# A change to a kernel

A Trainium2 kernel in raw Bass. Each change is traced through the code before it is run; then its result is given, and at the end why.

## The inputs

The reference program's inputs, by name, type and shape:

~~~text
x: float32 [4, 512, 512]
ctx_2048: float32 [4, 64, 512]
mask_BxS2_ik0: int32 [4, 64]
L0_xattn_Wq: float32 [512, 512]
L0_xattn_bq: float32 [512]
L0_xattn_Wk: float32 [512, 512]
L0_xattn_bk: float32 [512]
L0_xattn_Wv: float32 [512, 512]
L0_xattn_bv: float32 [512]
L0_xattn_Wo: float32 [512, 512]
L0_xattn_bo: float32 [512]
L0_xattn_ln_gamma: float32 [512]
L0_xattn_ln_beta: float32 [512]
L0_xattn_residual_scale: float32 []
L0_ffn_router_w: float32 [8, 512]
L0_ffn_down_w: float32 [8, 16, 512]
L0_ffn_up_w: float32 [8, 512, 16]
~~~

## The kernel

This version passes the check below. Parts that the changes do not touch are left out, as marked.

~~~python
from contextlib import ExitStack
import numpy as np
import concourse.bass as bass
from concourse import mybir
ALU = mybir.AluOpType
ACT = mybir.ActivationFunctionType
AX = mybir.AxisListType
F32 = mybir.dt.float32
F32R = mybir.dt.float32r
I32 = mybir.dt.int32
U8 = mybir.dt.uint8
P = 128
NH = 16
E = 8
EPS = 1e-5
RES_SCALE_MAX = 0.3
CLIP = 50.0
LIM = 10000.0
WARM = 14
FLT_MAX = float(np.finfo(np.float32).max)
FLT_MIN = float(np.finfo(np.float32).tiny)
RING_R = (
    "K0 K1 K2 K3 V0 V1 Q00 Q01 Q02 Q03 S00 S01 S02 S03 S04 S05 S06 S07 Q10 Q11 Q12 Q13 S10 S11 S12 S13 "
    "S14 S15 S16 S17 W00 W01 W02 Q20 W03 Q21 Q22 Q23 W10 W11 W12 W13 S20 S21 S22 S23 Q30 Q31 S24 S25 S26 "
    "S27 Q32 Q33 S30 S31 S32 S33 S34 S35 S36 S37 W20 W21 W22 W23 W30 W31 U00 W32 U01 U02 U03 W33 U10 U11 "
    "U12 U13 U20 U21 U22 U23 U30 U31 U32 U33")
RING_T = (
    "h00 h01 h02 h03 h10 h11 h12 h13 h20 h21 h22 h23 h30 h31 h32 h33 n00 n01 n02 n03 n10 n11 a00 n12 n13 "
    "a01 n20 n21 a10 n22 n23 n30 n31 a11 a20 n32 n33 a21 a30 a31")
RING_V = (
    "m0 s00 s01 v00 v01 v02 v03 s10 s11 v10 v11 v12 v13 f00 f01 s20 v20 v21 s21 v22 v23 f02 s30 s31 v30 "
    "v31 f03 f10 f11 v32 v33 f12 f13 f20 f21 f22 f23 f30 f31 f32 f33")
class Ring:
    def __init__(self, banks, uses, apart={}):
        self.banks = banks
        self.apart = apart
        self.all = uses.split()
    def kind(self, use):
        return self.apart.get(use[0], "")
    def bank(self, use):
        return self.all.index(use) % self.banks
    def count(self, use, every=False):
        kinds = ("", "Q") if every else (self.kind(use),)
        return sum(self.kind(u) in kinds for u in self.all[:self.all.index(use) + 1])
    def freed(self, use):
        at = self.all.index(use) - self.banks
        return None if at < 0 else (self.kind(self.all[at]), self.count(self.all[at]))
def build(nc, x, ctx_t, mask_t, wq_t, bq, wk_t, bk, wv_t, bv, wo_t, bo, gamma, beta, rs, router_t, down_t, up_t, out):
    B, S, H = x.shape
    T = ctx_t.shape[1] // B
    HD = H // NH
    EI = up_t.shape[0]
    EXP_I = EI // E
    KC = H // P
    NT = S // P
    NP = NH // 2
    FW = EI + E
    SCALE = 1.0 / float(np.sqrt(HD))
    EXP_HI = float(np.exp(np.float64(CLIP)))
    EXP_LO = float(np.exp(np.float64(-CLIP)))
    ONE = 1.0 + 1e-8
    assert T * 2 == P and H % P == 0 and S == NT * P and HD == 32 and NT == 4 and EI == P
    ring_r = Ring(4, RING_R, apart={"S": "S", "U": "U", "Q": "Q", "K": "Q"})
    ring_t = Ring(2, RING_T)
    ring_v = Ring(2, RING_V)
    stack = ExitStack()
    with stack:
        def sb(name, shape, dt=F32):
            return stack.enter_context(nc.sbuf_tensor(name, shape, dt))
        def sem(name):
            return stack.enter_context(nc.semaphore(name))
        def split(name, shape):
            return sb(name + "_hi", shape, F32R), sb(name + "_lo", shape, F32R)
        xs = sb("xs", [P, B * NT, H])
        stage = sb("stage", [P, 2 * KC, H])
        wq_raw, probs = stage[:, 0:KC, :], stage[:, :, :]
        wv_raw, wo_raw = xs[:, 2 * NT:2 * NT + KC, :], xs[:, 3 * NT:3 * NT + KC, :]
        wk = sb("wk", [P, KC, H])
        hs = sb("hs", [P, KC, H])
        cen, att = hs, wk
        ctx_sb = stage[:, KC:KC + 2, :].rearrange("p a n -> p (a n)").rearrange("p (k n) -> p k n", k=KC)
        wq_hi, wq_lo = split("wq", [P, KC, H])
        wo_hi, wo_lo = split("wo", [P, KC, H])
        dr_raw = sb("dr_raw", [P, KC, FW])
        dr_flat = dr_raw[:, :, :].rearrange("p k n -> p (k n)")
        ctx_words = KC * B * T // 4
        ctx_notnan, ctx_finite = (
            dr_flat[:, i * ctx_words:(i + 1) * ctx_words].bitcast(U8).rearrange("p (k n) -> p k n", k=KC)
            for i in range(2))
        dr_hl = sb("dr_hl", [P, KC, 2, FW], F32R)
        dr_hi, dr_lo = dr_hl[:, :, 0, :], dr_hl[:, :, 1, :]
        up_hi, up_lo = split("up", [EI, H])
        compare = sb("compare", [P, 4, NT * E * E])
        ctx_clean = compare[:, :, :]
        k_sb = sb("k_sb", [P, KC, B * T])
        v_sb = sb("v_sb", [P, B, 2, P])
        sum_ones = sb("sum_ones", [P, NT, 4, 2 * NT])
        q_sb = sb("q_sb", [P, KC, S])
        hst_hi, hst_lo = split("hst", [P, NT, KC, P])
        attt_hi, attt_lo = split("attt", [P, NT, KC, P])
        x1t_hi, x1t_lo = split("x1t", [P, NT, KC, P])
        hidden = sb("hidden", [P, NT * (EI + FW + EI)])
        hid_tanh = hidden[:, 0:NT * EI].rearrange("p (t n) -> p t n", t=NT)
        hid_lg = hidden[:, NT * EI:NT * (EI + FW)].rearrange("p (t n) -> p t n", t=NT)
        hid, lg = hid_lg[:, :, 0:EI], hid_lg[:, :, EI:FW]
        hid_out = hidden[:, NT * (EI + FW):]
        hidg = hid_out.rearrange("p (t n) -> p t n", t=NT)
        bv_bc, up_raw = hidden[:, 0:H], hidden[:, H:2 * H]
        ctx_lim = hidden[:, 0:KC * B * T].rearrange("p (k n) -> p k n", k=KC)
        hidt_hi, hidt_lo = split("hidt", [EI, NT, P])
        ident = sb("ident", [P, P])
        least = sb("least", [P, E, E])
        ones_k = sb("ones_k", [P, P], F32R)
        ones_f = sb("ones_f", [P, P])
        bo_raw = hid_out[0:33, :]
        bo_hl = sb("bo_hl", [P, H], F32R)
        bo_hi32 = hidt_hi[0:33, :, :].rearrange("p t n -> p (t n)")
        gamma_bc = sb("gamma_bc", [P, H])
        gamma_rs = gamma_bc
        beta_bc = sb("beta_bc", [P, H])
        bq_sb = sb("bq_sb", [P, KC])
        bk_sb = sb("bk_sb", [P, KC])
        rs_raw = sb("rs_raw", [P, 1])
# ... lines 124 to 143 left out
        n_rstd = sb("n_rstd", [P, NT])
        average = sb("average", [P, P])
        rz = sb("rz", [P, 2, P])
        lmax = sb("lmax", [P, NT])
# ... lines 148 to 155 left out
        def banks(name, n):
            return [stack.enter_context(nc.psum_tensor(f"{name}{i}", [P, 512], F32)) for i in range(n)]
        ps_r4 = stack.enter_context(nc.psum_tensor("ps_r", [P, 4 * 512], F32))
        ps_r = [ps_r4[:, 512 * k:512 * (k + 1)] for k in range(4)]
        ps_t, ps_v = banks("ps_t", 2), banks("ps_v", 2)
        x0_in, x0b_in, x1_in, x2_in, x3_in, ctx_in, ctxb_in, wq_in, wk_in, wkb_in, wv_in, wo_in, ffn_in = [
            sem(n) for n in ("x0_in", "x0b_in", "x1_in", "x2_in", "x3_in", "ctx_in", "ctxb_in", "wq_in", "wk_in", "wkb_in", "wv_in", "wo_in",
# ... lines 163 to 189 left out
        n_sq_ok, n_ve_ok, n_rstd_ok, x1t_hi_ok = sem("n_sq_ok"), sem("n_ve_ok"), sem("n_rstd_ok"), sem("x1t_hi_ok")
        w_st_ok, w_mv_ok, wo_mid_ok, bo_mid_ok = sem("w_st_ok"), sem("w_mv_ok"), sem("wo_mid_ok"), sem("bo_mid_ok")
        tanh_ok, cross_ok, lmax_ok, lsub_ok, lexp_ok = (
            sem("tanh_ok"), sem("cross_ok"), sem("lmax_ok"), sem("lsub_ok"), sem("lexp_ok"))
# ... lines 194 to 196 left out
        scratch = nc.dram_tensor("rz_scratch", [2, P, P], F32, kind="Internal").ap()
        block = stack.enter_context(nc.Block())
        def wide(w):
            return w.rearrange("(k p) n -> p k n", p=P)
        x_tiles = x.rearrange("b (t p) h -> p (b t) h", p=P)
        out_tiles = out.rearrange("b (t p) h -> p (b t) h", p=P)
        def rows(v, n):
            return v.rearrange("(a h) -> a h", a=1).broadcast_to([n, H])
        @block.sync
        def _(sp):
# ... lines 207 to 230 left out
            def load(b):
                if b == 2:
                    sp.wait_ge(mm_full, ring_r.count("V1", every=True))
                else:
                    sp.wait_ge(wo_lo_ok, KC)
                sp.dma_start(xs[:, b * NT:(b + 1) * NT, :], x_tiles[:, b * NT:(b + 1) * NT, :]
                             ).then_inc((x2_in, x3_in)[b - 2], 16)
            def spread(b, g):
                sp.wait_ge(v_free, ring_v.count(f"s{b}{g}"))
                if b:
                    sp.wait_ge(spread_ok, 64 * (2 * b + g - 1))
                sp.dma_start(scratch[g, :, :], rz[:, g, :]).then_inc(rz_out, 16)
                if b:
                    sp.wait_ge(attt_lo_ok, KC * (b - 1) + 2 * g + 2)
                sp.wait_ge(rz_out, 16 * (2 * b + g + 1))
                for i in range(4):
                    of_head = scratch[g, HD * i:HD * i + 2 * NT, :].rearrange("(a r) m -> a (r m)", a=1)
                    sp.dma_start(att[HD * i:HD * (i + 1), 2 * g:2 * g + 2, :].rearrange("p j n -> p (j n)"),
                                 of_head.broadcast_to([HD, 2 * S])).then_inc(spread_ok, 16)
            def store(b, t):
                sp.wait_ge(u_free, ring_r.count(f"U{b}{t}"))
                sp.dma_start(out_tiles[:, bass.ds(NT * b + t, 1), :],
                             xs[:, bass.ds(NT * b + t, 1), :]).then_inc(stored, 16)
# ... lines 254 to 281 left out
        def _(pe):
            def passes(dst, pairs, start=True, stop=True, late=()):
                n = len(pairs)
                for i, (w, m) in enumerate(pairs):
                    last = pe.matmul(dst, w, m, start=start and i == 0, stop=stop and i == n - 1)
                return last
            def take(use):
                freed = ring_r.freed(use)
                if freed:
                    pe.wait_ge(mm_freed[freed[0]], freed[1])
                return ring_r.bank(use)
            def take_one(ring, use, free):
                freed = ring.freed(use)
                if freed:
                    pe.wait_ge(free, freed[1])
                return ring.bank(use)
            def transposes(use, src):
                bank = ps_t[take_one(ring_t, use, t_free)]
                for c in range(len(src)):
                    mmi = pe.transpose(bank[:, c * P:(c + 1) * P], src[c], ident[:, :])
                mmi.then_inc(t_full, 1)
            def chunks(buffer, t):
                return [buffer[:, t, c * P:(c + 1) * P] for c in range(KC)]
            def hs_transpose(b, t):
                pe.wait_ge(hs_ok, NT * b + t + 1)
                transposes(f"h{b}{t}", chunks(hs, t))
            def query(b, m):
                k = take(f"Q{b}{m}")
                if m == 0:
                    pe.wait_ge(hst_hi_ok, NT * b + NT)
                cols = slice(m * P, (m + 1) * P)
                first = [(w[:, c, cols], hst_hi[:, :, c, :]) for c in range(KC) for w in (wq_hi, wq_lo)]
                passes(ps_r[k][:, :], first, stop=False)
                if m == 0:
                    pe.wait_ge(t_free, ring_t.count(f"h{b}3"))
                passes(ps_r[k][:, :], [(wq_hi[:, c, cols], hst_lo[:, :, c, :]) for c in range(KC)], start=False
                       ).then_inc(mm_full, 1)
            def keys(c):
                for m in range(KC):
                    bank = ps_r[ring_r.bank(f"K{m}")]
                    mmi = pe.matmul(bank[:, 0:B * T], wk[:, c, m * P:(m + 1) * P], ctx_clean[:, c, :],
                                    start=c == 0, stop=c == KC - 1)
                    if c == KC - 1:
                        mmi.then_inc(mm_full, 1)
            def values(j, half):
                k = take(f"V{j}")
                pe.wait_ge(wv_in, 16)
                mmi = passes(ps_r[k][:, :], [(ctx_clean[:, c, j * P:(j + 1) * P], wv_raw[:, c, :])
                                             for c in (2 * half, 2 * half + 1)], start=half == 0, stop=half == 1)
                if half == 1:
                    mmi.then_inc(mm_full, 1)
            def scores(b, r):
                pe.wait_ge(q_ok, ring_r.count(f"Q{b}{2 * r + 1}"))
                out = [ps_r[take(f"S{b}{4 * r + i}")] for i in range(4)]
                for j in range(2):
                    c = 2 * r + j
                    for i in range(4):
                        rows_in = slice(HD * i, HD * (i + 1))
                        mmi = pe.matmul(out[i][j * T:(j + 1) * T, :], k_sb[rows_in, c, b * T:(b + 1) * T],
                                        q_sb[rows_in, c, :], start=True, stop=True)
                        if j == 1 and i % 2 == 1:
                            mmi.then_inc(s_full, 1)
            def sums(b, g):
                k = take_one(ring_v, f"s{b}{g}", v_free)
                if b == 0:
                    pe.wait_ge(sum_ones_ok, 2 * NT)
                pe.wait_ge(probs_ok, KC * b + 2 * g + 2)
                for n in range(NT):
                    for i in range(4):
                        mmi = pe.matmul(ps_v[k][HD * i:HD * (i + 1), 0:P],
                                        sum_ones[:, n, :, :].rearrange("p a m -> p (a m)"),
                                        probs[:, 4 * g + i, n * P:(n + 1) * P], start=n == 0, stop=n == NT - 1)
                mmi.then_inc(v_full, 1)
            def weigh(b, g):
                bank = [ps_v[take_one(ring_v, f"v{b}{2 * g + j}", v_free)] for j in range(2)]
                if b == 0:
                    pe.wait_ge(mm_free, ring_r.count("V1"))
                for i in range(4):
                    for j in range(2):
                        rows_in = slice(T * j, T * (j + 1))
                        mmi = pe.matmul(bank[j][HD * i:HD * (i + 1), :], v_sb[rows_in, b, g, HD * i:HD * (i + 1)],
                                        probs[rows_in, 4 * g + i, :], start=True, stop=True)
                        if i == 3:
                            mmi.then_inc(v_full, 1)
            def project(b, t):
                if (b, t) == (0, 0):
                    pe.wait_ge(wo_hi_ok, KC)
                    pe.wait_ge(wo_lo_ok, KC)
                    pe.wait_ge(bo_step, 3)
                    pe.wait_ge(ones_ok, 1)
                pe.wait_ge(attt_hi_ok, KC * (b + 1))
                k = take(f"W{b}{t}")
                first = [(ones_k[:, :], bo_hl[:, :])]
                first += [(attt_hi[:, t, c, :], w[:, c, :]) for c in range(KC) for w in (wo_hi, wo_lo)]
                passes(ps_r[k][:, :], first, stop=False)
                pe.wait_ge(attt_lo_ok, KC * (b + 1))
                passes(ps_r[k][:, :], [(attt_lo[:, t, c, :], wo_hi[:, c, :]) for c in range(KC)], start=False
                       ).then_inc(mm_full, 1)
            def x1_transpose(b, t):
                pe.wait_ge(x1_ok, NT * b + t + 1)
                transposes(f"n{b}{t}", chunks(xs, NT * b + t))
            def expert_means():
                k = take_one(ring_v, "m0", v_free)
                pe.wait_ge(average_ok, 1)
                pe.wait_ge(ffn_in, 48)
                passes(ps_v[k][:, 0:FW], [(average[:, :], dr_raw[:, c, :]) for c in range(KC)]).then_inc(v_full, 1)
            def down(b, t):
                if (b, t) == (0, 0):
                    pe.wait_ge(ffn_hi_ok, 2)
                    pe.wait_ge(ffn_lo_ok, 2)
                k = take_one(ring_v, f"f{b}{t}", v_free)
                pe.wait_ge(x1t_hi_ok, NT * b + t + 1)
                both, cross = ps_v[k][:, 0:2 * FW], ps_v[k][:, FW:2 * FW]
                for c in range(KC):
                    pe.matmul(both, x1t_hi[:, t, c, :], dr_hl[:, c, :, :].rearrange("p a n -> p (a n)"),
                              start=c == 0, stop=False)
                pe.wait_ge(t_free, ring_t.count(f"n{b}{t}"))
                for c in range(KC):
                    mmi = pe.matmul(cross, x1t_lo[:, t, c, :], dr_hi[:, c, :], start=False, stop=c == KC - 1)
                mmi.then_inc(v_full, 1)
            def hid_transpose(b, j):
                pe.wait_ge(hidg_ok, 2 * b + j + 1)
                transposes(f"a{b}{j}", [hidg[:, 2 * j + i, :] for i in range(2)])
            def up(b, t):
                j = t // 2
                if t % 2 == 0:
                    pe.wait_ge(hidt_hi_ok, 2 * b + j + 1)
                k = take(f"U{b}{t}")
                passes(ps_r[k][:, :], [(hidt_hi[:, t, :], up_hi[:, :]), (hidt_hi[:, t, :], up_lo[:, :])], stop=False)
                if t % 2 == 0:
                    pe.wait_ge(t_free, ring_t.count(f"a{b}{j}"))
                passes(ps_r[k][:, :], [(hidt_lo[:, t, :], up_hi[:, :])], start=False).then_inc(u_full, 1)
            pe.wait_ge(average_ok, 1)
            for _ in range(WARM):
                pe.matmul(ps_r[3][:, 0:P], average[:, :], average[:, :], start=True, stop=True)
            for c in range(KC):
                pe.wait_ge(ctx_ok, c + 1)
                pe.wait_ge(wk_in if c < 2 else wkb_in, 16)
                keys(c)
            values(0, 0)
            values(0, 1)
            pe.wait_ge(ident_ok, 1)
            hs_transpose(0, 0)
            hs_transpose(0, 1)
            values(1, 0)
            hs_transpose(0, 2)
            hs_transpose(0, 3)
            values(1, 1)
            pe.wait_ge(wq_hi_ok, KC)
            pe.wait_ge(wq_lo_ok, KC)
            query(0, 0)
            query(0, 1)
            expert_means()
            query(0, 2)
            query(0, 3)
            hs_transpose(1, 0)
            scores(0, 0)
            hs_transpose(1, 1)
            hs_transpose(1, 2)
            scores(0, 1)
            sums(0, 0)
            hs_transpose(1, 3)
            query(1, 0)
            query(1, 1)
            query(1, 2)
            query(1, 3)
            sums(0, 1)
            hs_transpose(2, 0)
            weigh(0, 0)
            scores(1, 0)
            hs_transpose(2, 1)
            hs_transpose(2, 2)
            weigh(0, 1)
            scores(1, 1)
            hs_transpose(2, 3)
            sums(1, 0)
            project(0, 0)
            project(0, 1)
            project(0, 2)
            sums(1, 1)
            query(2, 0)
            project(0, 3)
            query(2, 1)
            weigh(1, 0)
            query(2, 2)
            weigh(1, 1)
            query(2, 3)
            hs_transpose(3, 0)
            hs_transpose(3, 1)
            project(1, 0)
            project(1, 1)
            hs_transpose(3, 2)
            project(1, 2)
            hs_transpose(3, 3)
            project(1, 3)
            x1_transpose(0, 0)
            x1_transpose(0, 1)
            down(0, 0)
            x1_transpose(0, 2)
            scores(2, 0)
            down(0, 1)
            query(3, 0)
            sums(2, 0)
            query(3, 1)
            weigh(2, 0)
            scores(2, 1)
            x1_transpose(0, 3)
            query(3, 2)
            sums(2, 1)
            query(3, 3)
            weigh(2, 1)
            scores(3, 0)
            x1_transpose(1, 0)
            x1_transpose(1, 1)
            scores(3, 1)
            down(0, 2)
            sums(3, 0)
            project(2, 0)
            project(2, 1)
            project(2, 2)
            sums(3, 1)
            project(2, 3)
            weigh(3, 0)
            hid_transpose(0, 0)
            x1_transpose(1, 2)
            down(0, 3)
            down(1, 0)
            down(1, 1)
            weigh(3, 1)
            project(3, 0)
            project(3, 1)
            x1_transpose(1, 3)
            hid_transpose(0, 1)
            down(1, 2)
            down(1, 3)
            x1_transpose(2, 0)
            up(0, 0)
            project(3, 2)
            up(0, 1)
            x1_transpose(2, 1)
            hid_transpose(1, 0)
            down(2, 0)
            up(0, 2)
            x1_transpose(2, 2)
            down(2, 1)
            x1_transpose(2, 3)
            x1_transpose(3, 0)
            x1_transpose(3, 1)
            up(0, 3)
            project(3, 3)
            hid_transpose(1, 1)
            down(2, 2)
            down(2, 3)
            up(1, 0)
            up(1, 1)
            hid_transpose(2, 0)
            down(3, 0)
            down(3, 1)
            up(1, 2)
            x1_transpose(3, 2)
            up(1, 3)
            x1_transpose(3, 3)
            hid_transpose(2, 1)
            down(3, 2)
            down(3, 3)
            up(2, 0)
            up(2, 1)
            hid_transpose(3, 0)
            up(2, 2)
            up(2, 3)
            hid_transpose(3, 1)
            up(3, 0)
            up(3, 1)
            up(3, 2)
            up(3, 3)
        @block.scalar
        def _(act):
            def hi(use, dst, done):
                act.wait_ge(t_full, ring_t.count(use))
                c = dst.shape[1]
                act.copy(dst, ps_t[ring_t.bank(use)][:, 0:c * P].rearrange("p (c n) -> p c n", c=c)
                         ).then_inc(done, 1)
            def hs_norm(b, t):
                if b == 0:
                    act.wait_ge(ln_rstd_ok, 3 * (t // 2) + 3)
                else:
                    act.wait_ge(ln_rstd_ok, 6 + 3 * b)
                    act.wait_ge(t_full, ring_t.count(f"h{b - 1}{t}"))
                if b == 3:
                    act.wait_ge(n_sq_ok, t + 1)
                tile = NT * b + t
                act.activation(hs[:, t, :], xs[:, bass.ds(tile, 1), :], ACT.Identity,
                               bias=ln_bias[:, bass.ds(tile, 1)], scale=ln_rstd[:, bass.ds(tile, 1)]
                               ).then_inc(hs_ok, 1)
            def query_out(b, m):
                act.wait_ge(mm_full, ring_r.count(f"Q{b}{m}", every=True))
                act.activation(q_sb[:, m, :], ps_r[ring_r.bank(f"Q{b}{m}")][:, :], ACT.Identity,
                               bias=bq_sb[:, m:m + 1]).then_inc(q_ok, 1)
            def key_out(m):
                act.wait_ge(mm_full, ring_r.count(f"K{m}", every=True))
                act.activation(k_sb[:, m, :], ps_r[ring_r.bank(f"K{m}")][:, 0:B * T], ACT.Identity,
                               bias=bk_sb[:, m:m + 1]).then_inc(q_ok, 1)
            def exp_scores(b, c):
                k = ring_r.bank(f"S{b}{2 * c}")
                act.wait_ge(s_full, KC * b + c + 1)
                act.activation(probs[:, 2 * c:2 * c + 2, :],
                               ps_r4[:, 512 * k:512 * (k + 2)].rearrange("p (c n) -> p c n", c=2), ACT.Exp, scale=SCALE
                               ).then_inc(exp_ok, 2)
            def hs_hi(b, t):
                hi(f"h{b}{t}", hst_hi[:, t, :, :], hst_hi_ok)
            def att_hi(b, c):
                act.wait_ge(v_free, ring_v.count(f"v{b}{c}"))
                act.copy(attt_hi[:, :, c, :], att[:, c, :].rearrange("p (t n) -> p t n", t=NT)).then_inc(attt_hi_ok, 1)
            def x1_hi(b, t):
                hi(f"n{b}{t}", x1t_hi[:, t, :, :], x1t_hi_ok)
            def hid_hi(b, j):
                hi(f"a{b}{j}", hidt_hi[:, 2 * j:2 * j + 2, :], hidt_hi_ok)
            def hidden_tanh(b, j):
                act.wait_ge(v_free, ring_v.count(f"f{b}{2 * j + 1}"))
                act.activation(hid_tanh[:, 2 * j:2 * j + 2, :], hid[:, 2 * j:2 * j + 2, :], ACT.Tanh, scale=0.5
                               ).then_inc(tanh_ok, 1)
            def exp_logits(b, j):
                act.wait_ge(lsub_ok, 2 * b + j + 1)
                act.activation(lexp[:, 2 * j:2 * j + 2, :], lsub[:, 2 * j:2 * j + 2, :], ACT.Exp).then_inc(lexp_ok, 1)
            def cross(b, t):
                act.wait_ge(v_full, ring_v.count(f"f{b}{t}"))
                act.wait_ge(n_rstd_ok, NT * b + t + 1)
                act.activation(hid_lg[:, t, :], ps_v[ring_v.bank(f"f{b}{t}")][:, FW:2 * FW], ACT.Identity,
                               scale=n_rstd[:, t:t + 1]).then_inc(cross_ok, 1)
            def projected_squares(b, t):
                n = NT * b + t + 1
                act.wait_ge(mm_full, ring_r.count(f"W{b}{t}", every=True))
                if b:
                    act.wait_ge(d_ve_ok, n - NT)
                    act.wait_ge(n_sq_ok, n - NT)
                act.activation(cen[:, t, :], ps_r[ring_r.bank(f"W{b}{t}")][:, :], ACT.Square,
                               accum_out=d_sq[:, t:t + 1]).then_inc(d_sq_ok, 1)
            def x1_squares(b, t):
                n = NT * b + t + 1
                act.wait_ge(x1_ok, n)
                if b:
                    act.wait_ge(n_ve_ok, n - NT)
                act.activation(cen[:, t, :], xs[:, bass.ds(NT * b + t, 1), :], ACT.Square, bias=n_sum[:, t:t + 1],
                               scale=-float(H), accum_out=n_sq[:, t:t + 1]).then_inc(n_sq_ok, 1)
            def up_high():
                act.wait_ge(ffn_in, 48)
                act.copy(up_hi[:, :], up_raw[:, :]).then_inc(ffn_hi_ok, 1)
            def experts_high():
                act.wait_ge(v_free, ring_v.count("m0"))
                act.copy(dr_hi[:, :, :], dr_raw[:, :, :]).then_inc(ffn_hi_ok, 1)
            def wo_high(c):
                act.wait_ge(wo_mid_ok, c + 1)
                act.copy(wo_hi[:, c, :], wo_raw[:, c, :]).then_inc(wo_hi_ok, 1)
# ... lines 635 to 718 left out
            projected_squares(1, 2)
            x1_hi(0, 0)
            x1_hi(0, 1)
            projected_squares(1, 3)
            cross(0, 0)
            x1_hi(0, 2)
            exp_scores(2, 0)
            exp_scores(2, 1)
# ... lines 727 to 731 left out
            exp_scores(2, 3)
            x1_hi(0, 3)
            att_hi(2, 0)
            att_hi(2, 1)
# ... lines 736 to 740 left out
            exp_scores(3, 1)
            x1_hi(1, 0)
            att_hi(2, 2)
            att_hi(2, 3)
            exp_scores(3, 2)
            exp_scores(3, 3)
            cross(0, 2)
            x1_hi(1, 1)
            x1_squares(1, 1)
            projected_squares(2, 0)
            x1_squares(1, 2)
            projected_squares(2, 1)
            projected_squares(2, 2)
            att_hi(3, 0)
            att_hi(3, 1)
            cross(0, 3)
            x1_hi(1, 2)
            hidden_tanh(0, 1)
            exp_logits(0, 1)
            cross(1, 0)
            cross(1, 1)
            hid_hi(0, 0)
            x1_squares(1, 3)
            projected_squares(2, 3)
            hidden_tanh(1, 0)
            exp_logits(1, 0)
            att_hi(3, 2)
            att_hi(3, 3)
            x1_squares(2, 0)
            projected_squares(3, 0)
            x1_squares(2, 1)
            x1_hi(1, 3)
            hid_hi(0, 1)
            cross(1, 2)
            projected_squares(3, 1)
            cross(1, 3)
            x1_hi(2, 0)
            hidden_tanh(1, 1)
            exp_logits(1, 1)
            x1_squares(2, 2)
            x1_squares(2, 3)
            projected_squares(3, 2)
            x1_hi(2, 1)
            hid_hi(1, 0)
            cross(2, 0)
            x1_hi(2, 2)
            cross(2, 1)
            x1_hi(2, 3)
            hidden_tanh(2, 0)
            exp_logits(2, 0)
            x1_hi(3, 0)
            x1_squares(3, 0)
            x1_squares(3, 1)
            x1_hi(3, 1)
            projected_squares(3, 3)
            hid_hi(1, 1)
            cross(2, 2)
            cross(2, 3)
            hidden_tanh(2, 1)
            exp_logits(2, 1)
            x1_squares(3, 2)
            cross(3, 0)
            x1_squares(3, 3)
            cross(3, 1)
            hid_hi(2, 0)
            hidden_tanh(3, 0)
            x1_hi(3, 2)
            exp_logits(3, 0)
            x1_hi(3, 3)
            hid_hi(2, 1)
            cross(3, 2)
            cross(3, 3)
            hidden_tanh(3, 1)
            exp_logits(3, 1)
            hid_hi(3, 0)
            hid_hi(3, 1)
        @block.vector
        def _(dve):
            def hold(semaphore, value):
                dve.wait_ge(semaphore, value)
                dve.nop(nofuse=True)
            def ln_stats(tiles):
                for t in tiles:
                    dve.bn_stats(ln_st[:, t, :], xs[:, t, :]).then_inc(ln_st_ok, 1)
                for t in tiles:
                    dve.wait_ge(ln_st_ok, t + 1)
                    dve.bn_aggr(ln_mv[:, t, :], ln_st[:, t, :]).then_inc(ln_mv_ok, 1)
            def lo(use, dst, hi_part, hi_ok, n):
                dve.wait_ge(hi_ok, n)
                c = dst.shape[1]
                src = ps_t[ring_t.bank(use)][:, 0:c * P].rearrange("p (c n) -> p c n", c=c)
                dve.tensor_tensor(dst, src, hi_part.bitcast(F32), ALU.subtract).then_inc(t_free, 1)
            def hs_lo(b, t):
                lo(f"h{b}{t}", hst_lo[:, t, :, :], hst_hi[:, t, :, :], hst_hi_ok, NT * b + t + 1)
            def x1_lo(b, t):
                lo(f"n{b}{t}", x1t_lo[:, t, :, :], x1t_hi[:, t, :, :], x1t_hi_ok, NT * b + t + 1)
            def hid_lo(b, j):
                ts = slice(2 * j, 2 * j + 2)
                lo(f"a{b}{j}", hidt_lo[:, ts, :], hidt_hi[:, ts, :], hidt_hi_ok, 2 * b + j + 1)
            def value_blocks(j):
                bank = ps_r[ring_r.bank(f"V{j}")]
                dve.wait_ge(mm_full, ring_r.count(f"V{j}", every=True))
                dve.wait_ge(bv_in, 16)
                for i in range(2):
                    for s in range(2):
                        rows_in, rows_out = slice(i * T, (i + 1) * T), slice(s * T, (s + 1) * T)
                        src = bank[rows_in, :].rearrange("p (g s m) -> p g s m", g=2, s=2)[:, :, s, :]
                        bias = bv_bc[rows_in, :].rearrange("p (g s m) -> p g s m", g=2, s=2)[:, :, s, :]
                        final = (i, s) == (1, 1)
                        if final:
                            dve.wait_ge(v_ok, 3 * (j + 1))
                        dve.tensor_tensor(v_sb[rows_out, 2 * j + i, :, :], src, bias, ALU.add
                                          ).then_inc(mm_free if final else v_ok, 1)
            def centre_experts():
                dve.wait_ge(v_full, ring_v.count("m0"))
                dve.tensor_tensor(dr_raw[:, :, :], dr_raw[:, :, :],
                                  ps_v[ring_v.bank("m0")][:, 0:FW].unsqueeze(1).broadcast_to([P, KC, FW]),
                                  ALU.subtract).then_inc(v_free, 1)
            def clip(b, c):
                ps = slice(2 * c, 2 * c + 2)
                dve.wait_ge(exp_ok, NP * b + 2 * c + 2)
                dve.tensor_scalar(probs[:, ps, :], probs[:, ps, :], EXP_LO, exp_max[:, b:b + 1], ALU.max, ALU.min
                                  ).then_inc(probs_ok, 1)
            def reciprocals(b, g):
                dve.wait_ge(v_full, ring_v.count(f"s{b}{g}"))
                dve.reciprocal(rz[:, g, :], ps_v[ring_v.bank(f"s{b}{g}")][:, 0:P]).then_inc(v_free, 1)
            def product(b, c):
                dve.wait_ge(spread_ok, 64 * (2 * b + c // 2 + 1))
                dve.wait_ge(v_full, ring_v.count(f"v{b}{c}"))
                dve.tensor_tensor(att[:, c, :], ps_v[ring_v.bank(f"v{b}{c}")][:, :], att[:, c, :], ALU.mult
                                  ).then_inc(v_free, 1)
            def scaled(b, t):
                n, bank = NT * b + t + 1, ps_r[ring_r.bank(f"W{b}{t}")]
                if (b, t) == (0, 0):
                    dve.wait_ge(rs_step, 4)
                dve.wait_ge(d_sq_ok, n)
                dve.tensor_tensor(cen[:, t, :], bank[:, :], gamma_rs[:, :], ALU.mult).then_inc(mm_free, 1)
            def residual(b, t):
                n, x_tile = NT * b + t + 1, xs[:, NT * b + t, :]
                dve.wait_ge(xb_ok, n)
                dve.wait_ge(mm_free, ring_r.count(f"W{b}{t}"))
                dve.wait_ge(d_rstd_ok, n)
                dve.scalar_tensor_tensor(x_tile, cen[:, t, :], d_rstd[:, t:t + 1], x_tile, ALU.mult, ALU.add,
                                         accum_out=n_sum[:, t:t + 1]).then_inc(x1_ok, 1)
            def add_cross(b, t):
                dve.wait_ge(cross_ok, NT * b + t + 1)
                dve.scalar_tensor_tensor(hid_lg[:, t, :], ps_v[ring_v.bank(f"f{b}{t}")][:, 0:FW], n_rstd[:, t:t + 1],
                                         hid_lg[:, t, :], ALU.mult, ALU.add).then_inc(v_free, 1)
            def largest(b, j):
                n, ts = 2 * b + j + 1, slice(2 * j, 2 * j + 2)
                dve.wait_ge(v_free, ring_v.count(f"f{b}{2 * j + 1}"))
                dve.tensor_reduce(lmax[:, ts], lg[:, ts, :], AX.X, ALU.max).then_inc(lmax_ok, 1)
                dve.wait_ge(lmax_ok, n)
                dve.tensor_tensor(lsub[:, ts, :], lg[:, ts, :], lmax[:, ts].unsqueeze(2).broadcast_to([P, 2, E]),
                                  ALU.subtract).then_inc(lsub_ok, 1)
            def gating(b, j):
                n, ts = 2 * b + j + 1, slice(2 * j, 2 * j + 2)
                dve.wait_ge(tanh_ok, n)
                dve.scalar_tensor_tensor(hid[:, ts, :], hid_tanh[:, ts, :], 1.0, hid[:, ts, :], ALU.add, ALU.mult
                                         ).then_inc(hid_ok, 1)
                dve.wait_ge(diff_ok, n)
                dve.tensor_tensor(beats[:, ts, :, :], diff[:, ts, :, :],
                                  least[:, :, :].unsqueeze(1).broadcast_to([P, 2, E, E]), ALU.is_gt
                                  ).then_inc(beats_ok, 1)
                dve.wait_ge(lexp_ok, n)
                dve.tensor_reduce(lsum[:, ts], lexp[:, ts, :], AX.X, ALU.add).then_inc(lsum_ok, 1)
                dve.wait_ge(beats_ok, n)
                dve.tensor_reduce(rank[:, ts, :], beats[:, ts, :, :], AX.X, ALU.add).then_inc(rank_ok, 1)
                dve.wait_ge(lsum_ok, n)
                dve.reciprocal(lrec[:, ts], lsum[:, ts]).then_inc(lrec_ok, 1)
                dve.wait_ge(rank_ok, n)
                dve.scalar_tensor_tensor(kept[:, ts, :], rank[:, ts, :], 1.5, lexp[:, ts, :], ALU.is_lt, ALU.mult
                                         ).then_inc(kept_ok, 1)
                dve.wait_ge(kept_ok, n)
                dve.wait_ge(lrec_ok, n)
                dve.scalar_tensor_tensor(gate[:, ts, :], kept[:, ts, :], 0.5,
                                         lrec[:, ts].unsqueeze(2).broadcast_to([P, 2, E]), ALU.mult, ALU.mult
                                         ).then_inc(gate_ok, 1)
                dve.wait_ge(gate_ok, n)
                dve.wait_ge(hid_ok, n)
                dve.tensor_tensor(hidg[:, ts, :].rearrange("p t (e i) -> p t e i", e=E),
                                  hid[:, ts, :].rearrange("p t (e i) -> p t e i", e=E),
                                  gate[:, ts, :].unsqueeze(3).broadcast_to([P, 2, E, EXP_I]), ALU.mult
                                  ).then_inc(hidg_ok, 1)
            def finish(b, t):
                dve.wait_ge(u_full, ring_r.count(f"U{b}{t}"))
                xt = xs[:, NT * b + t, :]
                dve.tensor_tensor(xt, ps_r[ring_r.bank(f"U{b}{t}")][:, :], xt, ALU.add).then_inc(u_free, 1)
            def batch_stats(b):
                dve.wait_ge((x1_in, x2_in, x3_in)[b - 1], 16)
                ln_stats(range(b * NT, (b + 1) * NT))
            def centre_wo(c):
                if c == 0:
                    dve.wait_ge(wo_in, 16)
                dve.bn_stats(w_st[:, c, :], wo_raw[:, c, :]).then_inc(w_st_ok, 1)
                hold(w_st_ok, c + 1)
                dve.bn_aggr(w_mv[:, c, :], w_st[:, c, :]).then_inc(w_mv_ok, 1)
                dve.wait_ge(w_mv_ok, c + 1)
                dve.tensor_scalar(wo_raw[:, c, :], wo_raw[:, c, :], w_mv[:, c, 0:1], None, ALU.subtract
                                  ).then_inc(wo_mid_ok, 1)
            def scale_gamma():
                dve.wait_ge(gamma_in, 16)
                dve.tensor_scalar(gamma_rs[:, :], gamma_bc[:, :], rs_sb[:, :], None, ALU.mult).then_inc(rs_step, 1)
            dve.memset(act_first[:, :], 0.0).then_inc(rs_step, 1)
            def wq_low(c):
                dve.wait_ge(wq_hi_ok, c + 1)
                dve.tensor_tensor(wq_lo[:, c, :], wq_raw[:, c, :], wq_hi[:, c, :].bitcast(F32), ALU.subtract
                                  ).then_inc(wq_lo_ok, 1)
            def clean(c):
                n = 4 * c
                dve.tensor_scalar(ctx_finite[:, c, :], ctx_sb[:, c, :], 0.0, 0.0, ALU.mult, ALU.is_equal
                                  ).then_inc(ctx_part, 1)
                dve.tensor_scalar(ctx_lim[:, c, :], ctx_sb[:, c, :], -LIM, LIM, ALU.max, ALU.min
                                  ).then_inc(ctx_part, 1)
                dve.tensor_tensor(ctx_notnan[:, c, :], ctx_sb[:, c, :], ctx_sb[:, c, :], ALU.is_equal
                                  ).then_inc(ctx_part, 1)
                dve.wait_ge(ctx_part, n + 3)
                dve.copy_predicated(ctx_clean[:, c, :], ctx_notnan[:, c, :], ctx_lim[:, c, :]).then_inc(ctx_part, 1)
                dve.wait_ge(ctx_part, n + 4)
                dve.copy_predicated(ctx_clean[:, c, :], ctx_finite[:, c, :], ctx_sb[:, c, :]).then_inc(ctx_ok, 1)
# ... lines 961 to 971 left out
            dve.wait_ge(mask_in, 32)
            dve.tensor_scalar(attend[:, :], mask_sb[:, :], 0.5, None, ALU.is_gt).then_inc(mask_step, 1)
            dve.wait_ge(mask_step, 1)
            dve.tensor_scalar(exp_max[:, :], attend[:, :], EXP_HI - EXP_LO, EXP_LO, ALU.mult, ALU.add
# ... lines 976 to 983 left out
            dve.wait_ge(bo_mid_ok, 2)
            dve.tensor_scalar(bo_raw[:, :], bo_raw[:, :], w_mv[0:33, KC, 0:1], None, ALU.subtract
                              ).then_inc(bo_mid_ok, 1)
            dve.wait_ge(bo_mid_ok, 3)
# ... lines 988 to 1086 left out
            scaled(2, 1)
            reciprocals(3, 1)
            scaled(2, 2)
            product(3, 0)
            product(3, 1)
            add_cross(0, 3)
            largest(0, 1)
            residual(1, 3)
            gating(0, 1)
            add_cross(1, 0)
            add_cross(1, 1)
            largest(1, 0)
            product(3, 2)
            product(3, 3)
            residual(2, 0)
            gating(1, 0)
            residual(2, 1)
            hid_lo(0, 0)
            x1_lo(1, 2)
            scaled(2, 3)
            scaled(3, 0)
            x1_lo(1, 3)
            add_cross(1, 2)
            residual(2, 2)
            add_cross(1, 3)
            largest(1, 1)
            residual(2, 3)
            gating(1, 1)
            hid_lo(0, 1)
            x1_lo(2, 0)
            scaled(3, 1)
            x1_lo(2, 1)
            hid_lo(1, 0)
            add_cross(2, 0)
            residual(3, 0)
            x1_lo(2, 2)
            add_cross(2, 1)
            largest(2, 0)
            x1_lo(2, 3)
            gating(2, 0)
            residual(3, 1)
            scaled(3, 2)
            x1_lo(3, 0)
            x1_lo(3, 1)
            finish(0, 0)
            finish(0, 1)
            finish(0, 2)
            finish(0, 3)
            scaled(3, 3)
            add_cross(2, 2)
            residual(3, 2)
            add_cross(2, 3)
            largest(2, 1)
            residual(3, 3)
            gating(2, 1)
            hid_lo(1, 1)
            add_cross(3, 0)
            add_cross(3, 1)
            largest(3, 0)
            finish(1, 0)
            gating(3, 0)
            finish(1, 1)
            hid_lo(2, 0)
            x1_lo(3, 2)
            finish(1, 2)
            x1_lo(3, 3)
            finish(1, 3)
            add_cross(3, 2)
            hid_lo(2, 1)
            add_cross(3, 3)
            largest(3, 1)
            finish(2, 0)
            gating(3, 1)
            finish(2, 1)
            hid_lo(3, 0)
            finish(2, 2)
            finish(2, 3)
            hid_lo(3, 1)
            finish(3, 0)
            finish(3, 1)
            finish(3, 2)
            finish(3, 3)
        @block.gpsimd
        def _(pool):
            def ln_power(i, first, last):
                some = slice(first, last)
                pool.wait_ge(ln_mv_ok, last)
                pool.tensor_scalar(ln_ve[:, some], ln_mv[:, some, 1], 1.0, EPS, ALU.mult, ALU.add).then_inc(ln_ve_ok, 1)
                pool.wait_ge(ln_ve_ok, i + 1)
                pool.tensor_tensor(ln_rstd[:, some], ln_ve[:, some], minus_half[:, some], ALU.pow
                                   ).then_inc(ln_rstd_ok, 1)
                pool.wait_ge(ln_rstd_ok, 3 * i + 1)
                pool.tensor_tensor(ln_bias[:, some], ln_mv[:, some, 0], ln_rstd[:, some], ALU.mult
                                   ).then_inc(ln_rstd_ok, 1)
                pool.wait_ge(ln_rstd_ok, 3 * i + 2)
                pool.tensor_scalar(ln_bias[:, some], ln_bias[:, some], -1.0, 0.0, ALU.mult, ALU.add
                                   ).then_inc(ln_rstd_ok, 1)
            def add_beta(b, t):
                if (b, t) == (0, 0):
                    pool.wait_ge(beta_in, 16)
                pool.wait_ge(hs_ok, NT * b + t + 1)
                xt = xs[:, NT * b + t, :]
                pool.tensor_tensor(xt, xt, beta_bc[:, :], ALU.add).then_inc(xb_ok, 1)
            def att_lo(b, c):
                pool.wait_ge(attt_hi_ok, KC * b + c + 1)
                pool.tensor_tensor(attt_lo[:, :, c, :], att[:, c, :].rearrange("p (t n) -> p t n", t=NT),
                                   attt_hi[:, :, c, :].bitcast(F32), ALU.subtract).then_inc(attt_lo_ok, 1)
            def residual_powers(b, t):
                n = NT * b + t + 1
                if (b, t) == (0, 0):
                    pool.wait_ge(rs_step, 3)
                pool.wait_ge(d_sq_ok, n)
                pool.tensor_scalar(d_ve[:, t:t + 1], d_sq[:, t:t + 1], rs_sq[:, :], EPS, ALU.mult, ALU.add
                                   ).then_inc(d_ve_ok, 1)
                pool.wait_ge(d_ve_ok, n)
                pool.tensor_tensor(d_rstd[:, t:t + 1], d_ve[:, t:t + 1], minus_half[:, 0:1], ALU.pow
                                   ).then_inc(d_rstd_ok, 1)
            def x1_powers(b, t):
                n = NT * b + t + 1
                pool.wait_ge(n_sq_ok, n)
                pool.tensor_scalar(n_ve[:, t:t + 1], n_sq[:, t:t + 1], 1.0 / float(H) ** 3, EPS, ALU.mult, ALU.add
                                   ).then_inc(n_ve_ok, 1)
                pool.wait_ge(n_ve_ok, n)
                pool.tensor_tensor(n_rstd[:, t:t + 1], n_ve[:, t:t + 1], minus_half[:, 0:1], ALU.pow
                                   ).then_inc(n_rstd_ok, 1)
            def rivals(b, j):
                ts = slice(2 * j, 2 * j + 2)
                mine = lg[:, ts, :].unsqueeze(3).broadcast_to([P, 2, E, E])
                other = lg[:, ts, :].unsqueeze(2).broadcast_to([P, 2, E, E])
                pool.wait_ge(v_free, ring_v.count(f"f{b}{2 * j + 1}"))
                pool.tensor_tensor(diff[:, ts, :, :], other, mine, ALU.subtract).then_inc(diff_ok, 1)
            def batch_power(b):
                ln_power(b + 1, b * NT, (b + 1) * NT)
            def wo_low(c):
                pool.wait_ge(wo_hi_ok, c + 1)
                pool.tensor_tensor(wo_lo[:, c, :], wo_raw[:, c, :], wo_hi[:, c, :].bitcast(F32), ALU.subtract
                                   ).then_inc(wo_lo_ok, 1)
            def up_low():
                pool.wait_ge(ffn_hi_ok, 1)
                pool.tensor_tensor(up_lo[:, :], up_raw[:, :], up_hi[:, :].bitcast(F32), ALU.subtract
                                   ).then_inc(ffn_lo_ok, 1)
            def experts_low():
                pool.wait_ge(ffn_hi_ok, 2)
                pool.tensor_tensor(dr_lo[:, :, :], dr_raw[:, :, :], dr_hi[:, :, :].bitcast(F32), ALU.subtract
                                   ).then_inc(ffn_lo_ok, 1)
            pool.memset(average[:, :], 1.0 / H).then_inc(average_ok, 1)
            pool.memset(ctx_clean[:, :, :], 0.0).then_inc(zeroed, 1)
            pool.memset(ident[:, :], 0.0).then_inc(zeroed, 1)
# ... lines 1235 to 1336 left out
def _transposed(a):
    return np.ascontiguousarray(np.swapaxes(a, -1, -2))
def kernel(x, ctx_2048, mask_BxS2_ik0, L0_xattn_Wq, L0_xattn_bq, L0_xattn_Wk, L0_xattn_bk, L0_xattn_Wv, L0_xattn_bv,
           L0_xattn_Wo, L0_xattn_bo, L0_xattn_ln_gamma, L0_xattn_ln_beta, L0_xattn_residual_scale, L0_ffn_router_w,
# ... lines 1341 to 1344 left out
    H = x.shape[-1]
# ... lines 1346 to 1365 left out
    args = [nc.dram_tensor(n, v.shape, mybir.dt.from_np(v.dtype), kind="ExternalInput").ap() for n, v in arrays.items()]
    args.append(nc.dram_tensor("out", x.shape, mybir.dt.float32, kind="ExternalOutput").ap())
    build(nc, *args)
    r = run_bass_kernel_spmd(nc, [arrays], core_ids=[0])
    return r.results[0]["out"]
~~~

## The check

Each version is built for the chip and then run in the instruction-level simulator with its race detector on. The run must end, and the outputs must be finite and agree with the reference within bounds. A version can fail by a data race, a semaphore race, a deadlock, NaN or inf, wrong values, a read of memory that it has not written, or a refusal by the build. The simulator fills memory that was never written with NaN and refuses most reads of bytes that still belong to an earlier tile.

## Change 1, to the kernel above

~~~diff
--- before.py
+++ after.py
@@ -23,7 +23,7 @@
     "K0 K1 K2 K3 V0 V1 Q00 Q01 Q02 Q03 S00 S01 S02 S03 S04 S05 S06 S07 Q10 Q11 Q12 Q13 S10 S11 S12 S13 "
     "S14 S15 S16 S17 W00 W01 W02 Q20 W03 Q21 Q22 Q23 W10 W11 W12 W13 S20 S21 S22 S23 Q30 Q31 S24 S25 S26 "
     "S27 Q32 Q33 S30 S31 S32 S33 S34 S35 S36 S37 W20 W21 W22 W23 W30 W31 U00 W32 U01 U02 U03 W33 U10 U11 "
-    "U12 U13 U20 U21 U22 U23 U30 U31 U32 U33")
+    "Z0 Z1 U12 U13 Z2 Z3 U20 U21 U22 U23 Z4 U30 U31 U32 U33")
 RING_T = (
     "h00 h01 h02 h03 h10 h11 h12 h13 h20 h21 h22 h23 h30 h31 h32 h33 n00 n01 n02 n03 n10 n11 a00 n12 n13 "
     "a01 n20 n21 a10 n22 n23 n30 n31 a11 a20 n32 n33 a21 a30 a31")
@@ -44,7 +44,7 @@
         return sum(self.kind(u) in kinds for u in self.all[:self.all.index(use) + 1])
     def freed(self, use):
         at = self.all.index(use) - self.banks
-        return None if at < 0 else (self.kind(self.all[at]), self.count(self.all[at]))
+        return None if at < 0 or self.all[at][0] == "Z" else (self.kind(self.all[at]), self.count(self.all[at]))
 def build(nc, x, ctx_t, mask_t, wq_t, bq, wk_t, bk, wv_t, bv, wo_t, bo, gamma, beta, rs, router_t, down_t, up_t, out):
     B, S, H = x.shape
     T = ctx_t.shape[1] // B
@@ -60,7 +60,7 @@
     EXP_LO = float(np.exp(np.float64(-CLIP)))
     ONE = 1.0 + 1e-8
     assert T * 2 == P and H % P == 0 and S == NT * P and HD == 32 and NT == 4 and EI == P
-    ring_r = Ring(4, RING_R, apart={"S": "S", "U": "U", "Q": "Q", "K": "Q"})
+    ring_r = Ring(4, RING_R, apart={"S": "S", "U": "U", "Q": "Q", "K": "Q", "Z": "Z"})
     ring_t = Ring(2, RING_T)
     ring_v = Ring(2, RING_V)
     stack = ExitStack()
@@ -411,6 +411,10 @@
                 if t % 2 == 0:
                     pe.wait_ge(t_free, ring_t.count(f"a{b}{j}"))
                 passes(ps_r[k][:, :], [(hidt_lo[:, t, :], up_hi[:, :])], start=False).then_inc(u_full, 1)
+            def warm(i):
+                k = take(f"Z{i}")
+                for _ in range(2):
+                    pe.matmul(ps_r[k][:, 0:P], average[:, :], average[:, :], start=True, stop=True)
             pe.wait_ge(average_ok, 1)
             for _ in range(WARM):
                 pe.matmul(ps_r[3][:, 0:P], average[:, :], average[:, :], start=True, stop=True)
@@ -537,9 +541,13 @@
             hid_transpose(2, 0)
             down(3, 0)
             down(3, 1)
+            warm(0)
+            warm(1)
+            x1_transpose(3, 2)
             up(1, 2)
-            x1_transpose(3, 2)
             up(1, 3)
+            warm(2)
+            warm(3)
             x1_transpose(3, 3)
             hid_transpose(2, 1)
             down(3, 2)
@@ -549,6 +557,7 @@
             hid_transpose(3, 0)
             up(2, 2)
             up(2, 3)
+            warm(4)
             hid_transpose(3, 1)
             up(3, 0)
             up(3, 1)
@@ -803,8 +812,8 @@
             x1_squares(3, 3)
             cross(3, 1)
             hid_hi(2, 0)
+            x1_hi(3, 2)
             hidden_tanh(3, 0)
-            x1_hi(3, 2)
             exp_logits(3, 0)
             x1_hi(3, 3)
             hid_hi(2, 1)
@@ -1144,8 +1153,8 @@
             add_cross(3, 1)
             largest(3, 0)
             finish(1, 0)
+            finish(1, 1)
             gating(3, 0)
-            finish(1, 1)
             hid_lo(2, 0)
             x1_lo(3, 2)
             finish(1, 2)
~~~

### Trace

1. The diff, hunk by hunk.
 - `RING_R`: the last line becomes `Z0 Z1 U12 U13 Z2 Z3 U20 U21 U22 U23 Z4 U30 U31 U32 U33`. It alters the `ps_r` banks from U12 on, and the free waits.
 - `freed`: returns None when the use one lap back starts with "Z".
 - `apart`: adds kind "Z".
 - `warm(i)`: a take, then two fp32 matmuls from `average` into `ps_r[k][:, 0:P]`, with no increment.
 - PE order: warm(0), warm(1), then `x1_transpose(3, 2)` ahead of `up(1, 2)`; warm(2), warm(3) after `up(1, 3)`; warm(4) after `up(2, 3)`.
 - Activation order: `x1_hi(3, 2)` ahead of `hidden_tanh(3, 0)`.
 - Vector order: `finish(1, 1)` ahead of `gating(3, 0)`.

2. Ring positions. Counting from K0 = 0 gives W22 = 64, U00 = 68, W32 = 69, U01 = 70, U02 = 71, U03 = 72, W33 = 73, U10 = 74, U11 = 75. Then Z0 = 76 (bank 0), Z1 = 77 (1), U12 = 78 (2), U13 = 79 (3), Z2 = 80 (0), Z3 = 81 (1), U20 = 82 (2), U21 = 83 (3), U22 = 84 (0), U23 = 85 (1), Z4 = 86 (2), U30 = 87 (3), U31 = 88 (0), U32 = 89 (1), U33 = 90 (2). The PE calls run in exactly this order.

3. Do the new names disturb any count? `kinds = ("", "Q") if every else (self.kind(use),)` leaves kind "Z" out of both forms. So U counts stay 1 to 16, and `mm_full` counts for W and Q stay as before. `u_full` and `u_free` are raised once per `up` and `finish`, and both go in ring order. Counts hold.

4. Free waits, one by one.
 - Z0 looks at 72, U03: `u_free` at least 4.
 - Z1 looks at 73, W33: kind "", count 2 V + 16 W = 18 on the "" entry.
 - U12 looks at U10 (5), U13 at U11 (6).
 - Z2 and Z3 look at Z0 and Z1: None.
 - U20 looks at U12 (7), U21 at U13 (8).
 - U22 and U23 look at Z2 and Z3: None.
 - Z4 looks at U20 (9), U30 at U21 (10), U31 at U22 (11), U32 at U23 (12).
 - U33 looks at Z4: None.
 The definition of `mm_freed` is left out, but key "U" was already needed by U10 and key "" by U00 (W22), so no new key is asked for. A "Z" key never comes out of `freed`.

5. Is a None take safe? U22 on bank 0 follows Z2, Z0, then U03. U03's reader `finish(0, 3)` was awaited by Z0 on the same PE queue, and nobody reads Z0 or Z2. Bank 1 is likewise: W33 was awaited by Z1. Its two readers are `projected_squares(3, 3)` and `scaled(3, 3)`, and the latter raises `mm_free` only after `d_sq_ok`, so both are finished. U33 on bank 2 follows Z4, which waited for `finish(2, 0)`. The Trainium skill's page on TensorE states that matmuls start and complete in program order, which orders Z against the next U. No engine shares a bank with a Z write.

6. Does a Z write contaminate a sum? `passes` begins with `start=start and i == 0`. Per the skill's PSUM page the first flagged matmul clears the bank's bits and overwrites, so the Z product in columns 0 to 127 is replaced when U22, U23 and U33 start. No accumulation group is open in a Z's bank while it runs. Each `up` completes its group before returning.

7. Are the operands legal and written? `average` is [128, 128] fp32, set by the pool memset, and PE waits `average_ok` before the initial WARM loop, which uses the same operand form. No printed line writes it again.

8. `x1_transpose(3, 2)` ahead of `up(1, 2)`. RING_T gives a11 = 33, a20 = 34, n32 = 35, n33 = 36, a21 = 37; the call order on PE is still a11, a20, n32, n33, a21. n32 waits `t_free` 34, raised by `hid_lo(1, 1)`, and `x1_ok` 15. It reads `xs` tile 14, which `up(1, 2)` does not touch. Could `x1_hi(3, 2)` now overwrite `x1t_hi[:, 2]` too early? Its last reader is `down(2, 2)`, which PE issues before n32; `t_full` of n32 implies it completed. The `x1t_lo` write sits behind `x1t_hi_ok`, so it is covered too.

9. `hidt_hi` for `up(1, 2)` and `up(1, 3)` is overwritten by `hid_hi(2, 1)`, which waits for a21's `t_full`; PE issues a21 after both ups. `hid_hi(3, 0)` follows a30, which is after `up(2, 0)` and `up(2, 1)`; `hid_hi(3, 1)` follows a31, after `up(2, 2)` and `up(2, 3)`. Nothing escapes here.

10. Activation swap: can `x1_hi(3, 2)` block `hidden_tanh(3, 0)` in a cycle? It needs n32, which needs warm(0) (`finish(0, 3)`), warm(1) (`scaled(3, 3)`), `residual(3, 2)` and `hid_lo(1, 1)`. All four precede `gating(3, 0)` on Vector, the first place that needs `tanh_ok` 7. Earlier on PE, `down(3, 1)` needs `add_cross(2, 3)`, also earlier. On Activation the instructions before it end with `cross(3, 1)` and `hid_hi(2, 0)`, both served by PE work before warm(0). No cycle.

11. Vector swap: `finish(1, 1)` waits `u_full` 6, from `up(1, 1)`, which precedes `hid_transpose(2, 0)` on PE. `up(1, 1)` asks only U02's free and a01, early. Does `gating(3, 0)` lose an order? It writes `hidg[:, 0:2]`, last read by `hid_transpose(2, 0)`. `cross(3, 0)` waits f30's `v_full`, from `down(3, 0)`, issued after that transpose, and `add_cross(3, 0)` precedes the gating. The order survives.

12. The rest of the tail. `up(1, 2)` and `up(1, 3)` need `finish(1, 0)` and `finish(1, 1)`, both before the gating. n33 needs `hid_lo(2, 0)`, then `x1_hi(3, 3)` follows. `up(2, 0)` needs `finish(1, 2)` and `up(2, 1)` needs `finish(1, 3)`; on Vector these sit right by `x1_lo(3, 2)` and `x1_lo(3, 3)`, before `add_cross(3, 2)`, and need only work PE issued earlier. `up(2, 2)` needs `hid_lo(2, 1)`, behind `add_cross(3, 2)`, behind `cross(3, 2)`, behind `down(3, 2)`: all earlier on PE.

13. warm(4) needs `finish(2, 0)`, which comes before `gating(3, 1)` and needs only `up(2, 0)`. `hid_transpose(3, 1)` then needs `gating(3, 1)`, fed by `hidden_tanh(3, 1)`, which Activation runs before `hid_hi(3, 0)`. `up(3, 0)` needs 10, `finish(2, 1)`; `up(3, 1)` needs 11 and `up(3, 2)` 12, from `finish(2, 2)` and `finish(2, 3)`, which precede `hid_lo(3, 1)`. `up(3, 2)` also needs that `hid_lo(3, 1)`, whose source a31 is already issued. The chain drains. The left-out pool order, with `rivals(3, 0)`, is unseen, but its waits are not touched.

14. Weighing. No fault was found. The riskiest new access is U22, U23 and U33 entering a bank with no wait of their own; Z0, Z1 and Z4 carry the wait through `pe.wait_ge(mm_freed[freed[0]], freed[1])` on the same in-order queue. The new cross-engine wait of `x1_hi(3, 2)` is met by work ahead of it. The forecast is that the version passes.

Verdict before the run: it passes the check (chance of passing: 93 in 100).

### Result

The version passed the check.

## Why change 1 passed

A near version failed with a data race:

~~~text
PsumBankConflict: PSUM bank conflict (core 0): Activation READ(ps_v0) and the earlier PE WRITE(ps_v0) both use PSUM bank 6, partitions 0-31, and nothing orders them: the earlier instruction is PE instruction #967 and engine Activation is only synchronized with PE instructions through #958.
Prior Instruction I-1445 :  PE Matmult out=[dt.float32@ps_v0_set+384:[[512, 128], [1, 128]]] in=[dt.float32@average_set:[[128, 128], [1, 128]], dt.float32@average_set:[[128, 128], [1, 128]]] start_tensor_calc=True stop_tensor_calc=True tile_size=(128, 128) tile_position=(0, 0) 
[cut]
~~~

From that version to this one (the hunks that bear on the fault; 3 others are left out):

~~~diff
--- before.py
+++ after.py
@@ -24,5 +24,5 @@
     "S14 S15 S16 S17 W00 W01 W02 Q20 W03 Q21 Q22 Q23 W10 W11 W12 W13 S20 S21 S22 S23 Q30 Q31 S24 S25 S26 "
     "S27 Q32 Q33 S30 S31 S32 S33 S34 S35 S36 S37 W20 W21 W22 W23 W30 W31 U00 W32 U01 U02 U03 W33 U10 U11 "
-    "U12 U13 U20 U21 U22 U23 U30 U31 U32 U33")
+    "Z0 Z1 U12 U13 Z2 Z3 U20 U21 U22 U23 Z4 U30 U31 U32 U33")
 RING_T = (
     "h00 h01 h02 h03 h10 h11 h12 h13 h20 h21 h22 h23 h30 h31 h32 h33 n00 n01 n02 n03 n10 n11 a00 n12 n13 "
@@ -45,5 +45,5 @@
     def freed(self, use):
         at = self.all.index(use) - self.banks
-        return None if at < 0 else (self.kind(self.all[at]), self.count(self.all[at]))
+        return None if at < 0 or self.all[at][0] == "Z" else (self.kind(self.all[at]), self.count(self.all[at]))
 def build(nc, x, ctx_t, mask_t, wq_t, bq, wk_t, bk, wv_t, bv, wo_t, bo, gamma, beta, rs, router_t, down_t, up_t, out):
     B, S, H = x.shape
@@ -61,5 +61,5 @@
     ONE = 1.0 + 1e-8
     assert T * 2 == P and H % P == 0 and S == NT * P and HD == 32 and NT == 4 and EI == P
-    ring_r = Ring(4, RING_R, apart={"S": "S", "U": "U", "Q": "Q", "K": "Q"})
+    ring_r = Ring(4, RING_R, apart={"S": "S", "U": "U", "Q": "Q", "K": "Q", "Z": "Z"})
     ring_t = Ring(2, RING_T)
     ring_v = Ring(2, RING_V)
@@ -413,5 +413,7 @@
                 passes(ps_r[k][:, :], [(hidt_lo[:, t, :], up_hi[:, :])], start=False).then_inc(u_full, 1)
             def warm(i):
-                pe.matmul(ps_v[0][:, 3 * P:4 * P], average[:, :], average[:, :], start=True, stop=True)
+                k = take(f"Z{i}")
+                for _ in range(2):
+                    pe.matmul(ps_r[k][:, 0:P], average[:, :], average[:, :], start=True, stop=True)
             pe.wait_ge(average_ok, 1)
             for _ in range(WARM):
@@ -542,17 +544,9 @@
             warm(0)
             warm(1)
+            x1_transpose(3, 2)
+            up(1, 2)
+            up(1, 3)
             warm(2)
             warm(3)
-            warm(4)
-            warm(5)
-            warm(6)
-            warm(7)
-            warm(8)
-            up(1, 2)
-            x1_transpose(3, 2)
-            up(1, 3)
-            warm(9)
-            warm(10)
-            warm(11)
             x1_transpose(3, 3)
             hid_transpose(2, 1)
~~~

The likeliest place to break is a warm-up matmul entering a PSUM bank that another engine may still be reading. Here `k = take(f"Z{i}")` gives each filler a turn in `ring_r`. Z0 waits for U03's `finish`, Z1 for the "" count 18 (W33, `scaled(3, 3)`) and Z4 for U20's `finish`. Z2 and Z3 get None, but Z0 and Z1 already waited for banks 0 and 1 on the same in-order PE queue, and nothing reads a Z result. U22, U23 and U33 follow the Z writes on that queue and begin with `start=True`.

The near version wrote `ps_v[0][:, 3 * P:4 * P]` with no wait. `down(3, 1)` (f31, index 38, bank 0 of `ps_v`) directly precedes its warm-up calls. Of PE's work after that, `cross(3, 1)` waits for none: its waits are that `down`'s `v_full` and `n_rstd_ok`. It then reads columns 136 to 271. Likely #958 is the last matmul of `down(3, 1)` and #967 is `warm(8)`, the ninth filler; the message does not name the reading function.

The columns are disjoint, yet the message reports bank 6. The deciding rule is in the message and in the Trainium skill's PSUM page: two engines conflict by bank and quadrant, not by address. On a chip the near version's overlap could raise `PSUM_COLLISION` (not run).

The trace in hindsight. The verdict holds, with two slips that do not touch it. Step 11 says that `up(1, 1)` asks for a01: with t = 1 it has no transpose wait of its own, and the transpose behind it is a10, awaited in `up(1, 0)`, also before `hid_transpose(2, 0)`. Step 1 is too broad on the banks: U20 to U23 move by four places and keep theirs, as the positions in step 2 show. Steps 4 and 5 decided it. Recounted, Z0 = 76 looks back to U03 = 72, Z1 = 77 to W33 = 73 (count 18), Z4 = 86 to U20 = 82 (count 9), and U22, U23 and U33 look back to Z2, Z3 and Z4. Step 8's `t_free` 34 and `x1_ok` 15 also recount.

Step 4 rested on the left-out definition of `mm_freed`, and step 13 on the unseen pool order; the pass settles both for the simulator. It also settles the reordering doubts of steps 8 to 13: no cycle was met.

To carry over. When filler matmuls are added to keep TensorE busy, check that each one is ordered after the other engines' earlier accesses to its PSUM bank and quadrants (an earlier wait on the same in-order PE queue serves too) and that their later accesses there are ordered after it; disjoint columns are no protection.
